# A change to a kernel

A Trainium2 kernel in raw Bass. Each change is traced through the code before it is run; then its result is given, and at the end why.

## The inputs

From the reference program:

~~~python
kernel_name = 'mk_conv_preact_d4_conv_nhwc128_e787d1'
~~~

The reference program's inputs, by name, type and shape:

~~~text
x: float32 [2, 128, 128, 128]
L0_conv_Wq: float32 [128, 128]
L0_conv_bq: float32 [128]
L0_conv_Wk: float32 [128, 128]
L0_conv_bk: float32 [128]
L0_conv_Wv: float32 [128, 128]
L0_conv_bv: float32 [128]
L0_conv_Wp: float32 [128, 128]
L0_conv_bp: float32 [128]
L0_conv_bias_table: float32 [2209, 4]
L1_conv_w1: float32 [128, 128, 16, 2]
L1_conv_w2: float32 [128, 128, 16, 2]
L1_conv_ff_w0: float32 [128, 512]
L1_conv_ff_b0: float32 [512]
L1_conv_ff_w1: float32 [512, 128]
L1_conv_ff_b1: float32 [128]
L1_conv_ln_g: float32 [128]
L1_conv_ln_b: float32 [128]
L2_conv_Wf: float32 [128, 128]
L2_conv_bf: float32 [128]
L2_conv_Wi: float32 [128, 128]
L2_conv_bi: float32 [128]
L2_conv_Wd: float32 [128, 128]
L2_conv_bd: float32 [128]
L2_conv_A_real: float32 [64, 7, 7]
L2_conv_A_imag: float32 [64, 7, 7]
L2_conv_B_real: float32 [64, 7, 7]
L2_conv_B_imag: float32 [64, 7, 7]
L3_conv_W_in: float32 [512, 128]
L3_conv_conv_w: float32 [256, 1, 3, 3]
L3_conv_conv_b: float32 [256]
L3_conv_x_proj_w: float32 [4, 40, 256]
L3_conv_dt_proj_w: float32 [4, 256, 8]
L3_conv_dt_proj_b: float32 [4, 256]
L3_conv_A_logs: float32 [1024, 16]
L3_conv_Ds: float32 [1024]
L3_conv_ln_w: float32 [256]
L3_conv_ln_b: float32 [256]
L3_conv_W_out: float32 [128, 256]
~~~

## The kernel

This version passes the check below. Parts that the changes do not touch are left out, as marked.

~~~python
from contextlib import ExitStack
import numpy as np
import concourse.bass as bass
from concourse import mybir
F32 = mybir.dt.float32
BF16 = mybir.dt.bfloat16
ALU = mybir.AluOpType
ACT = mybir.ActivationFunctionType
AXX = mybir.AxisListType.X
B, HW, C = 2, 128, 128
L = HW * HW
EPS = 1e-5
class Lane:
    def __init__(self, sem):
        self.sem, self.items, self.first = sem, [], []
        self.linked = False
    def do(self, fn, *args, after=(), **kw):
        if self.linked and self.items:
            after = [*after, (self, len(self.items) - 1)]
        self.items.append([fn, args, kw, [*self.first, *after], False])
        self.first = []
        return (self, len(self.items) - 1)
    def number(self):
        self.count, n = [], 0
        for it in self.items:
            n += it[4]
            self.count.append(n)
    def play(self, eng):
        seen = {}
        for fn, args, kw, after, marked in self.items:
# ... lines 31 to 35 left out
            for src, v in need.items():
                if v > seen.get(src, 0):
                    eng.wait_ge(src.sem, v)
# ... lines 39 to 47 left out
class Ring:
    def __init__(self, bufs):
        self.bufs, self.n = bufs, 0
        self.held = [[] for _ in bufs]
    def take(self):
        i = self.n % len(self.bufs)
        self.n += 1
        w, self.held[i] = self.held[i], []
        return i, self.bufs[i], w
class Core:
    def __init__(self, nc, ctx):
        self.nc, self.ctx = nc, ctx
        self.lanes = {}
        for n in ("pe", "act", "dve", "pool", "sp"):
            self.lanes[n] = Lane(ctx.enter_context(nc.semaphore(f"s_{n}")))
        self.chans = []
        self.words = 51600
        self.mem = ctx.enter_context(nc.sbuf_tensor("mem", [128, self.words], F32))
        self.ps = ctx.enter_context(nc.psum_tensor("ps", [128, 8, 512], F32))
        self.low = self.top = 0
        self.nchan = 0
    def chan(self):
        self.nchan += 1
        c = Chan(self.ctx.enter_context(self.nc.semaphore(f"d{self.nchan}")))
        self.chans.append(c)
        return c
    def buf(self, *shape, dt=F32, parts=128):
        n = int(np.prod(shape))
        words = n if dt == F32 else (n + 1) // 2
        assert self.top + words <= self.words, (self.top, words)
        a = self.mem[0:parts, self.top:self.top + words]
        self.top += words
        if dt != F32:
            a = a.bitcast(dt)
        if len(shape) == 2:
            a = a.rearrange("p (a b) -> p a b", a=shape[0])
        elif len(shape) == 3:
            a = a.rearrange("p (a b c) -> p a b c", a=shape[0], b=shape[1])
        return a
    def dma(self, chan, out, in_, after=(), lane="sp"):
        ln = self.lanes[lane]
        eng = {"sp": self.nc.sync, "pool": self.nc.gpsimd, "act": self.nc.scalar}[lane]
        chan.n += 16
        ln.do(lambda o=out, i=in_, s=chan.sem, e=eng: e.dma_start(o, i).then_inc(s, 16), after=after)
        return (chan, chan.n)
# ... lines 93 to 96 left out
        for ln in self.lanes.values():
# ... lines 98 to 100 left out
        for ln in self.lanes.values():
# ... lines 102 to 107 left out
        for ln in self.lanes.values():
# ... lines 109 to 126 left out
    nc, V, S, T = k.nc, k.lanes["dve"], k.lanes["act"], k.lanes["pe"]
    mv, sm = d["mv"], d["sm"]
# ... lines 129 to 141 left out
    t = V.do(nc.vector.scalar_tensor_tensor, out=d["nb"], in0=sm[:, 0:2], scalar=-1.0, in1=d["rs"],
             op0=ALU.mult, op1=ALU.mult, after=[t])
    return t
def first_stats(k, d, xin):
    nc, V = k.nc, k.lanes["dve"]
    ring = Ring([k.buf(4096) for _ in range(4)])
# ... lines 148 to 158 left out
def layer0(k, d, I, xin, xout):
    nc = k.nc
    V, S, T = k.lanes["dve"], k.lanes["act"], k.lanes["pe"]
    ps = k.ps
# ... lines 163 to 171 left out
    scale = 32 ** -0.5
# ... lines 173 to 178 left out
    xnr = Ring([k.buf(9, 8, 16) for _ in range(2)])
    chr_ = [k.chan() for _ in range(NO)]
    held = [[] for _ in range(NO)]
# ... lines 182 to 185 left out
    outr = Ring([k.buf(16, 128) for _ in range(2)])
# ... lines 187 to 199 left out
        w, held[i] = held[i], []
# ... lines 201 to 205 left out
        j, xn, w = xnr.take()
# ... lines 207 to 209 left out
        rs, nb = d["rs"][:, b:b + 1], d["nb"][:, b:b + 1]
        ts = []
# ... lines 212 to 253 left out
        xnr.held[j] = [t for t in tk]
# ... lines 255 to 257 left out
    st = {}
# ... lines 259 to 275 left out
        qi, qt = octs[b, 2 * wi + 1 + t]
# ... lines 277 to 281 left out
        j, tl, w = Tr.take()
# ... lines 283 to 287 left out
        Sp.held[i] = [tm]
        tn = V.do(nc.vector.tensor_scalar, mxc[:, 1:2], mxc[:, 0:1], -1.0, None, ALU.mult, after=[tm])
        st[n] = {"tn": tn, "T": (j, tl), "m": mxc}
# ... lines 291 to 297 left out
        j, tl = u["T"]
        pi, p, w = Pr.take()
# ... lines 300 to 302 left out
        Tr.held[j] = [te]
# ... lines 304 to 306 left out
        pi, p = u["P"]
        i, q, w = PTp.take()
        j, pt, w2 = PTr.take()
# ... lines 310 to 314 left out
        t2 = S.do(nc.scalar.copy, pt[:, 512:1024], q[:, 512:1024], after=[tt, *w2])
        Pr.held[pi] = [tt]
        PTp.held[i] = [t1, t2]
# ... lines 318 to 325 left out
        m, o_, w = wn["O"]
# ... lines 327 to 331 left out
        PTr.held[j] = [tt]
# ... lines 333 to 351 left out
        m, o_, oi, ob, t2 = wn["fin"]
        tt = T.do(nc.tensor.transpose, o_[:, 128:256], ob, d["ident"], after=[t2])
        Osb.held[oi] = [tt]
# ... lines 355 to 357 left out
        t3 = S.do(nc.scalar.activation, ot[:, 128 * t:128 * t + 128], o_[:, 128:256], ACT.Identity,
                  bias=bv4[:, 2:3], after=[tt, *w])
        misc.held[m] = [t3]
# ... lines 361 to 383 left out
    N = len(units) // B
# ... lines 385 to 390 left out
def layer1(k, d, I, xin, xout):
    nc = k.nc
    V, S, T, G_ = k.lanes["dve"], k.lanes["act"], k.lanes["pe"], k.lanes["pool"]
    ps = k.ps
    stats = d["stats2"]
    xn = k.buf(128, 128)
# ... lines 397 to 400 left out
    XT = Ring([k.buf(4, 128) for _ in range(2)])
# ... lines 402 to 408 left out
    t_c = k.dma(c0, idft, I["idft"])
# ... lines 410 to 421 left out
    sqr = Ring([over(512) for _ in range(2)])
    sdr = Ring([over(512) for _ in range(2)])
    yr = Ring([over(512) for _ in range(2)])
    xr = Ring([over(512) for _ in range(4)])
    outr = Ring([over(512) for _ in range(3)])
    cx = [k.chan() for _ in range(4)]
    cin = [k.chan() for _ in range(4)]
    cxr = [k.chan() for _ in range(4)]
    co = [k.chan() for _ in range(3)]
# ... lines 431 to 436 left out
    for b in range(B):
        rs, nb = d["rs"][:, b:b + 1], d["nb"][:, b:b + 1]
        tx = []
# ... lines 440 to 448 left out
        for dr in range(2):
# ... lines 450 to 467 left out
            for g in range(32):
# ... lines 469 to 472 left out
                    tt = T.do(nc.tensor.transpose, p[:, j * 128:(j + 1) * 128], src, d["ident"],
                              after=[*w, *(tx if dr else tx[0:2 * (g // 8) + 2])])
                xi, xt, w2 = XT.take()
# ... lines 476 to 483 left out
            for ky in range(16):
                i, p, w = Gp.take()
                o_ = p[:, 0:256]
# ... lines 487 to 499 left out
            def inverse(g, gi, gt, t_ev):
# ... lines 501 to 507 left out
                else:
                    o_ = hs[:, :, 4 * g:4 * g + 4]
# ... lines 510 to 515 left out
            for g in range(32):
# ... lines 517 to 521 left out
                gi, gt, w2 = gT.take()
# ... lines 523 to 531 left out
        h1p, h2p, mp = Ring(bank[0:3]), Ring(bank[3:5]), Ring(bank[5:8])
# ... lines 533 to 553 left out
        def f2(n):
# ... lines 555 to 560 left out
            j, h2, w2 = h2r.take()
# ... lines 562 to 564 left out
        def f3(n):
            j, h2, ev = u[n]["h2"]
            i, p, w = mp.take()
            tt = T.do(nc.tensor.matmul, p, d["avg"], h2, start=True, stop=True, after=[*w, ev])
            di, dd, w2 = ddr.take()
            t1 = V.do(nc.vector.tensor_tensor, dd, h2, p, ALU.subtract, after=[tt, ev, *w2])
            mp.held[i] = [t1]
            h2r.held[j] = [t1]
            qi, sq, w3 = sqr.take()
# ... lines 574 to 576 left out
        def f4(n):
            qi, sq, t2 = u[n]["sq"]
            i, p, w = mp.take()
            tt = T.do(nc.tensor.matmul, p, d["avg"], sq, start=True, stop=True, after=[*w, t2])
            sqr.held[qi] = [tt]
            si, sd, w2 = sdr.take()
            t1 = V.do(nc.vector.tensor_scalar, sd, p, EPS, None, ALU.add, after=[tt, *w2])
# ... lines 584 to 586 left out
        def f5(n):
            si, sd, t2 = u[n]["sd"]
            di, dd, t1 = u[n]["dd"]
            yi, y, w = yr.take()
            t3 = V.do(nc.vector.reciprocal, sd, sd, after=[t2])
            t4 = V.do(nc.vector.tensor_tensor, y, dd, sd, ALU.mult, after=[t3, *w])
            sdr.held[si] = [t4]
            ddr.held[di] = [t4]
            t5 = V.do(nc.vector.tensor_scalar, y, y, sm[:, 5:6], sm[:, 6:7], ALU.mult, ALU.add, after=[t4])
            xi, x, tl = u[n]["x"]
            oi, o_, w = outr.take()
            t6 = G_.do(nc.gpsimd.tensor_tensor, o_, y, x, ALU.add, after=[t5, tl, *w])
            yr.held[yi] = [t6]
            xr.held[xi] = [t6]
            t7 = V.do(nc.vector.bn_stats, stats[:, b, n * 6:n * 6 + 6], o_, after=[t6])
            ds = k.dma(co[oi], xout[:, b, n * 512:(n + 1) * 512], o_, after=[t6])
# ... lines 603 to 611 left out
def layer2(k, d, I, xin, xout):
    nc = k.nc
    V, S, T, P = k.lanes["dve"], k.lanes["act"], k.lanes["pe"], k.lanes["pool"]
    stats = d["stats2"]
    N = 512
# ... lines 617 to 628 left out
    V.linked = P.linked = True
# ... lines 630 to 640 left out
    for _ in range(2):
# ... lines 642 to 654 left out
    def load(n):
# ... lines 656 to 659 left out
        t1 = k.dma(c[1], s["xc"], xin[:, :, sl], after=fr)
# ... lines 661 to 663 left out
        for b in range(B):
            for h in range(2):
                t3 = k.dma(c[3], s["res"][64 * b:64 * b + 64, h, :], xin[64 * h:64 * h + 64, b, sl], after=fr)
        loads[n] = (t0, t1, t2, t3)
    load(0)
    for n in range(NC):
# ... lines 670 to 672 left out
        for ln in (V, S, T, P):
            ln.first = ln.first + list(fr)
        sp = {}
        for i, (nm, w) in enumerate((("Ar", kern[:, 0, :]), ("Ai", nk[:, 0, :]), ("Br", kern[:, 1, :]),
                                     ("Bi", nk[:, 1, :]))):
# ... lines 678 to 680 left out
        for b in range(B):
            t["xc"] = S.do(nc.scalar.activation, s["xc"][:, b, :], s["xc"][:, b, :], ACT.Identity,
                           bias=d["nb"][:, b:b + 1], scale=d["rs"][:, b:b + 1], after=[t_xc])
# ... lines 684 to 689 left out
        for gi, gn in enumerate(("f", "g", "e")):
            for h in range(2):
# ... lines 692 to 701 left out
                else:
                    ev = S.do(nc.scalar.activation, s[gn][:, h, :], p, ACT.Sigmoid,
                              bias=bg[:, 2 * gi + h:2 * gi + h + 1], after=[tt, t_bg])
# ... lines 705 to 709 left out
        for h in range(2):
            t["xp"] = S.do(nc.scalar.activation, s["xp"][:, h, :], s["xp"][:, h, :], ACT.Identity,
                           bias=pk[:, 2 * h + 1:2 * h + 2], scale=pk[:, 2 * h:2 * h + 1], after=[t_xp, t_pk])
# ... lines 713 to 716 left out
        for h, nm in enumerate(("Ar", "Ai")):
            t["A"] = V.do(nc.vector.tensor_tensor, s["A"][:, h, :], s["u3"], sp[nm][1], ALU.mult, after=[t["u3"]])
# ... lines 719 to 748 left out
        P.do(nc.gpsimd.tensor_tensor, s["w2"][:, 0, :], s["p12"], ii, ALU.mult)
        t["w2"] = P.do(nc.gpsimd.tensor_tensor, s["w2"][:, 1, :], s["m22"], ii, ALU.mult)
        P.do(nc.gpsimd.tensor_tensor, s["w2"][:, 0, :], s["e"][:, 0, :], s["w2"][:, 0, :], ALU.subtract,
             after=[t["w2"]])
        t["Mv"] = P.do(nc.gpsimd.tensor_tensor, s["w2"][:, 1, :], s["e"][:, 1, :], s["w2"][:, 1, :], ALU.add)
# ... lines 754 to 756 left out
        v("b1", "u3", ALU.subtract, "u2", "u3", "u2")
# ... lines 758 to 774 left out
        v("b2", "u2", ALU.subtract, "b2", "b2", "u2")
        v("u1", "a2", ALU.mult, "u3", "a2", "u3")
        v("u2", "a2", ALU.mult, "m2", "a2", "m2")
        v("u2", "b2", ALU.subtract, "u2", "u2", "b2")
# ... lines 779 to 786 left out
        v("b2", "b2", ALU.subtract, "u3", "b2", "u3")
        al = s["u4"].unsqueeze(1).broadcast_to([128, 2, N])
        be = s["b2"].unsqueeze(1).broadcast_to([128, 2, N])
        t["r1"] = V.do(nc.vector.tensor_tensor, s["w2"], s["w2"], al, ALU.mult, after=[t["Mv"], t["u4"]])
        t["r2"] = P.do(nc.gpsimd.tensor_tensor, s["sp"], s["sp"], be, ALU.mult, after=[t["b2"], t["Mv"]])
        if n + 1 < NC:
            load(n + 1)
        t["r3"] = P.do(nc.gpsimd.tensor_tensor, s["w2"], s["w2"], s["sp"], ALU.add, after=[t["r1"], t["r2"]])
        oi, o_, w = outs.take()
        t["o"] = P.do(nc.gpsimd.tensor_tensor, o_, s["w2"], s["res"], ALU.add, after=[t["r3"], tr, *w])
        for h in range(2):
            t["st"] = V.do(nc.vector.bn_stats, d["statp"][:, h, n * 6:n * 6 + 6], o_[:, h, :], after=[t["o"]])
        for b in range(B):
            for h in range(2):
                td = k.dma(couts[oi], xout[64 * h:64 * h + 64, b, n * N:(n + 1) * N],
                           o_[64 * b:64 * b + 64, h, :], after=[t["o"]])
        outs.held[oi] = [t["st"], td]
        done[n % 2] = [t["st"], t["o"], t["xp"], tt]
    V.linked = P.linked = False
    mvp = k.buf(2, 2)
    for h in range(2):
        ta = V.do(nc.vector.bn_aggr, mvp[:, h, :], d["statp"][:, h, :], after=[t["st"]])
    for b in range(B):
        for h in range(2):
            tt = T.do(nc.tensor.matmul, bank[4][64 * h:64 * h + 64, 2 * b:2 * b + 2],
                      d["ident"][:, 64 * b:64 * b + 64], mvp[:, h, :], start=True, stop=True,
                      after=[ta, *pr.held[0]])
    return V.do(nc.vector.tensor_copy, d["mv"].rearrange("p a b -> p (a b)"), bank[4][:, 0:4], after=[tt])
def layer3(k, d, I, xin, xout):
    nc = k.nc
    V, S, T, P = k.lanes["dve"], k.lanes["act"], k.lanes["pe"], k.lanes["pool"]
    ps = k.ps
    U, Y = d["U"], d["Y"]
# ... lines 820 to 822 left out
    c0 = k.chan()
# ... lines 824 to 830 left out
    for st in strips.bufs:
        t_z = V.do(nc.vector.memset, st, 0.0)
    craw = [k.chan() for _ in range(2)]
    u1 = Ring([k.buf(4, 32, 32) for _ in range(2)])
    u2 = Ring([k.buf(4, 32, 32) for _ in range(2)])
    cu1 = [k.chan() for _ in range(2)]
    cu2 = [k.chan() for _ in range(2)]
    pr = Ring([ps[:, i, :] for i in range(8)])
    rl = {}
    order = [(b, g) for b in range(B) for g in range(4)]
    def load1(n):
# ... lines 842 to 845 left out
        rl[n] = (i, rw, o, r1 - r0, k.dma(craw[i], rw[:, o:o + r1 - r0, :].rearrange("p a b -> p (a b)"),
                                          xin[:, b, r0 * 128:r1 * 128], after=w))
    load1(0)
    for n, (b, g) in enumerate(order):
        i, rw, o, nr, ld = rl.pop(n)
        j, st, w = strips.take()
        if g in (0, 3) and n > 1:
            t_z = V.do(nc.vector.memset, st[:, 0 if g == 0 else 33, :], 0.0, after=w)
        tn = S.do(nc.scalar.activation, st[:, o:o + nr, 1:129], rw[:, o:o + nr, :], ACT.Identity,
                  bias=d["nb"][:, b:b + 1], scale=d["rs"][:, b:b + 1], after=[ld, *w, t_z])
        raws.held[i] = [tn]
        if n + 1 < len(order):
            load1(n + 1)
        for h in range(2):
            a1, o1, w1 = u1.take()
            a2, o2, w2 = u2.take()
            for r4 in range(8):
                pi, p, wp_ = pr.take()
                for tap in range(9):
                    dy, dx = tap // 3, tap % 3
                    tt = T.do(nc.tensor.matmul, p.rearrange("p (r c) -> p r c", r=4),
                              cwb[:, tap, h * 128:(h + 1) * 128],
                              st[:, 4 * r4 + dy:4 * r4 + dy + 4, dx:dx + 128],
                              start=(tap == 0), stop=(tap == 8), after=[*wp_, tn, t_cw, t_z])
                ev = S.do(nc.scalar.activation, o1[:, :, 4 * r4:4 * r4 + 4, :],
                          p.rearrange("p (r a c) -> p a r c", r=4, a=4), ACT.Silu,
                          bias=cb[:, h:h + 1], after=[tt, *w1])
                pr.held[pi] = [ev]
            for a in range(4):
                ln, eng = (V, nc.vector) if a % 2 else (P, nc.gpsimd)
                t_c = ln.do(eng.tensor_copy, o2[:, a, :, :], o1[:, a, :, :].rearrange("p r c -> p c r"),
                            after=[ev, *w2])
                if a == 2:
                    t_c2 = t_c
            d1 = k.dma(cu1[a1], U[0, b, h, :, g * 4096:(g + 1) * 4096], o1.rearrange("p a r c -> p (a r c)"),
                       after=[ev])
            d2 = k.dma(cu2[a2], U[1, b, h].rearrange("p (a q l) -> p a q l", a=4, q=4)[:, :, g, :],
                       o2.rearrange("p a r c -> p a (r c)"), after=[t_c, t_c2])
            u1.held[a1] = [t_c, t_c2, d1]
            u2.held[a2] = [d2]
# ... lines 886 to 897 stand in the diff
    R1 = k.buf(TL)
    Mb = k.buf(TL, dt=BF16)
    S3r = Ring([k.buf(TL, dt=BF16) for _ in range(2)])
# ... lines 901 to 928 stand in the diff
        if first:
            i, bufs, w = par.take()
            k.dma(cpar[i], bufs[0].rearrange("p a b -> p (a b)"), I["xproj"][kk], after=w)
            k.dma(cpar[i], bufs[1][96:104, :], I["dtw"][kk], after=w)
            tp = k.dma(cpar[i], bufs[2].rearrange("p a b -> p (a b)"), I["par"][kk], after=w)
            ta = S.do(nc.scalar.activation, bufs[3], bufs[2][:, :, 0:16], ACT.Exp, after=[tp, *w])
            ta = V.do(nc.vector.tensor_scalar, bufs[3], bufs[3], -1.0, None, ALU.mult, after=[ta])
            parn[b, kk] = (i, bufs, tp, ta)
        e["par"] = parn[b, kk]
        i, u, w = ur.take()
# ... lines 939 to 966 stand in the diff
                tt = T.do(nc.tensor.matmul, p[:, q * 512:(q + 1) * 512], dtw[96:104, h * 128:(h + 1) * 128],
# ... lines 968 to 1004 stand in the diff
            t = S.do(nc.scalar.activation, a[:, h, :], de[:, h, :], ACT.Exp, scale=A[:, h, m:m + 1],
                     after=[td, ta, *w])
        r["dA"] = (j, a, t)
        qi, dq, tq = e["du"]
        bj, bb, tb = r["B"]
        j, q, w = dBu.take()
        t2 = P.do(nc.gpsimd.tensor_tensor, q, dq, bb.unsqueeze(1).broadcast_to([128, 2, TL]), ALU.mult,
                  after=[tq, tb, *w])
        Bb.held[bj] = [t2]
        r["dBu"] = (j, q, t2)
# ... lines 1015 to 1020 stand in the diff
        r = E[it]
# ... lines 1022 to 1108 stand in the diff
    lnp = k.buf(2, 2)
    c0 = k.chan()
# ... lines 1111 to 1217 stand in the diff
    with ExitStack() as ctx:
        k = Core(nc, ctx)
        d = {}
        d["grp"] = k.buf(128)
        d["ident"] = k.buf(128)
        d["avg"] = k.buf(128)
        d["rs"] = k.buf(2)
        d["nb"] = k.buf(2)
        d["mv"] = k.buf(2, 2)
        d["sm"] = k.buf(8)
        d["stats"] = k.buf(2, 192)
# ... lines 1229 to 1235 stand in the diff
        d["t_const"] = k.dma(cc, d["avg"], I["avg"])
        k.low = k.top
        t = first_stats(k, d, xin)
        t = norm_params(k, d, d["stats"], [t])
        x = xin
        fns = LAYERS
        for n, lay in enumerate(layers):
            k.phase()
            y = out if n == len(layers) - 1 else scratch[n % 2]
            t = fns[lay](k, d, I, x, y)
            if n < len(layers) - 1:
                k.phase()
                norm_params(k, d, d["stats"], [t], aggregate=lay != 2)
            x = y
        k.play()
def _rel_index():
    q = np.arange(256)
    o, cb, r, c = np.meshgrid(np.arange(4), np.arange(2), np.arange(8), np.arange(16), indexing="ij")
    rk, ck = (8 * o + r).ravel(), (16 * cb + c).ravel()
    rq, cq = 8 + q // 32, q % 32
    return (47 * (rq[:, None] - rk + 23) + cq[:, None] - ck + 23) % (47 * 47)
def _lay(inputs):
    g = {n: np.asarray(a) for n, a in inputs.items()}
    f = np.float32
    I = {"x": np.ascontiguousarray(g["x"].transpose(3, 0, 1, 2).reshape(128, B, L))}
    for n in "qkvp":
        I["w" + n] = np.ascontiguousarray(g[f"L0_conv_W{n}"].T)
    I["b0"] = np.stack([g[f"L0_conv_b{n}"] for n in "qkvp"], 1)
    t = g["L0_conv_bias_table"].T[:, _rel_index()]
    I["rel"] = np.ascontiguousarray(t.reshape(4, 2, 128, 1024).transpose(2, 1, 0, 3).reshape(128, 8192))
    a = np.arange(128)
    I["grp"] = (a[:, None] // 4 == a // 4).astype(f) / 4
    I["ident"] = np.eye(128, dtype=f)
    I["avg"] = np.full((128, 128), 1 / 128, f)
    I["wf"] = np.ascontiguousarray(np.stack([g[f"L1_conv_w{n}"].transpose(0, 2, 3, 1) for n in (1, 2)])
                                   .reshape(2, 128, 4096))
    y, m = np.arange(128), np.arange(16)
    th = 2 * np.pi * ((y[:, None] * m) % 128) / 128
    n_ = 128 ** -0.5
    I["dft"] = (np.stack([np.sin(th), np.cos(th), -np.sin(th)], 2).reshape(128, 48) * n_).astype(f)
    w = np.where(m == 0, 1.0, 2.0) * n_
    I["idft"] = np.stack([w * np.cos(th), -w * np.sin(th)], 2).reshape(128, 32).T.astype(f)
    I["ff0"] = g["L1_conv_ff_w0"]
    I["ff1"] = g["L1_conv_ff_w1"].reshape(4, 128, 128).transpose(1, 0, 2).reshape(128, 512)
    I["b1"] = np.concatenate([g["L1_conv_ff_b0"].reshape(4, 128).T] +
                             [g["L1_conv_" + n][:, None] for n in ("ff_b1", "ln_g", "ln_b")], 1)
    I["wg"] = np.concatenate([g[f"L2_conv_W{n}"] for n in "fid"], 1)
    bg = [g[f"L2_conv_b{n}"][64 * h:64 * h + 64] for n in "fid" for h in range(2)]
    I["bg"] = np.stack([np.concatenate([v, v]) for v in bg], 1)
    kern = np.zeros((128, 4, 2, 64), f)
    for i, n in enumerate("AB"):
        re, im = (g[f"L2_conv_{n}_{p}"].reshape(64, 49).T[:, None, :] for p in ("real", "imag"))
        kern[0:49, i], kern[64:113, i] = re, im
        kern[0:49, 2 + i], kern[64:113, 2 + i] = im, re
    I["kern"] = kern.reshape(128, 512)
    p, q = np.arange(49) // 7, np.arange(49) % 7
    u = np.arange(128)
    ph = (u[None, :, None] * (60 + p)[:, None, None] + u[None, None, :] * (60 + q)[:, None, None]) % 128
    ph = (2 * np.pi * ph / 128).reshape(49, L)
    basis = np.zeros((128, L), f)
    basis[0:49], basis[64:113] = np.cos(ph), np.sin(ph)
    I["basis"] = basis
    win = g["L3_conv_W_in"].T
    I["winx"], I["winz"] = win[:, 0:256], win[:, 256:512]
# ... lines 1300 to 1316 stand in the diff
def _build(nc, arrays, layers=(0, 1, 2, 3)):
    I = {n[3:]: nc.dram_tensor(n, a.shape, mybir.dt.from_np(a.dtype), kind="ExternalInput").ap()
         for n, a in arrays.items()}
    out = nc.dram_tensor("out_dram", (128, B, L), F32, kind="ExternalOutput").ap()
    scratch = [nc.dram_tensor(f"scr{i}", (128, B, L), F32).ap() for i in range(2)]
    program(nc, I, I["x"], scratch, out, layers)
def kernel(**inputs):
    import concourse.bacc as _bacc
    from concourse.bass_utils import run_bass_kernel_spmd as _run
    arrays = {f"in_{n}": np.ascontiguousarray(a) for n, a in _lay(inputs).items()}
    nc = _bacc.Bacc("TRN2", target_bir_lowering=False, num_devices=1)
    _build(nc, arrays)
    r = _run(nc, [arrays], core_ids=[0])
    return np.ascontiguousarray(r.results[0]["out_dram"].reshape(128, B, HW, HW).transpose(1, 2, 3, 0))
~~~

## The check

Each version is built for the chip and then run in the instruction-level simulator with its race detector on. The run must end, and the outputs must be finite and agree with the reference within bounds. A version can fail by a data race, a semaphore race, a deadlock, NaN or inf, wrong values, a read of memory that it has not written, or a refusal by the build. The simulator fills memory that was never written with NaN and refuses most reads of bytes that still belong to an earlier tile.

## Change 1, to the kernel above

~~~diff
--- before.py
+++ after.py
@@ -886,12 +886,15 @@
         strips.held[j] = [tt]
     k.phase()
     TL = 1024
-    NCH = L // TL
-    selw = k.buf(32, 128, dt=BF16)
+    NCH, NB = L // TL, TL // 128
+    selw = k.buf(16, 128, dt=BF16)
     c0 = k.chan()
     t_sel = k.dma(c0, selw.rearrange("p a b -> p (a b)"), I["sel"])
-    par = Ring([(k.buf(2, 104), k.buf(256), k.buf(2, 18), k.buf(2, 16)) for _ in range(2)])
+    par = Ring([(k.buf(2, 120), k.buf(256), k.buf(2, 18), k.buf(2, 16)) for _ in range(2)])
     cpar = [k.chan() for _ in range(2)]
+    dsum = k.buf(2, 4)
+    cds = k.chan()
+    t_ds = k.dma(cds, dsum.rearrange("p a b -> p (a b)"), I["ds"])
     ur = Ring([k.buf(2, TL) for _ in range(2)])
     cu = [k.chan() for _ in range(2)]
     X = k.buf(TL)
@@ -901,28 +904,28 @@
     dl = Ring([k.buf(2, TL) for _ in range(2)])
     du = Ring([k.buf(2, TL) for _ in range(2)])
     tmp = k.buf(2, TL)
-    Bb = Ring([k.buf(TL) for _ in range(2)])
-    Cb = Ring([k.buf(TL) for _ in range(3)])
-    dA = Ring([k.buf(2, TL) for _ in range(2)])
-    dBu = Ring([k.buf(2, TL) for _ in range(2)])
-    hr = Ring([k.buf(2, TL) for _ in range(2)])
-    hcr = Ring([k.buf(2, TL) for _ in range(2)])
-    yo = Ring([k.buf(2, TL) for _ in range(1)])
-    yp = Ring([k.buf(2, TL) for _ in range(1)])
+    CT = Ring([k.buf(NB, 24) for _ in range(2)])
+    Bb = Ring([k.buf(TL) for _ in range(3)])
+    dA = Ring([k.buf(2, TL) for _ in range(3)])
+    dBu = Ring([k.buf(2, TL) for _ in range(3)])
+    hr = Ring([k.buf(2, TL) for _ in range(3)])
+    accr = Ring([k.buf(NB, 256) for _ in range(2)])
+    cacc, cy = [k.chan() for _ in range(2)], [k.chan() for _ in range(2)]
     state = k.buf(2, 16)
-    cy, cyp = [k.chan() for _ in range(1)], [k.chan() for _ in range(1)]
     pp = Ring([ps[:, 0:2, :].rearrange("p a b -> p (a b)"), ps[:, 2:4, :].rearrange("p a b -> p (a b)")])
-    yps = ps[:, 4:8, :].rearrange("p (h a) b -> p h (a b)", h=2)
+    hT = Ring([ps[:, 4 + i, :].rearrange("p (j c) -> p j c", j=2) for i in range(4)])
     chunks = []
     for b in range(B):
-        for kk in (0, 2, 1, 3):
+        for kk in range(4):
             cs = range(NCH) if kk < 2 else range(NCH - 1, -1, -1)
             chunks += [(b, kk, c, n == 0) for n, c in enumerate(cs)]
     C_ = {}
     held_X, held_M, held_tmp = [], [], []
     parn = {}
-    y_free = [[]]
     y_done = {}
+    for o in range(2):
+        t_D = V.do(nc.vector.tensor_tensor, dsum[:, :, o:o + 1], dsum[:, :, o:o + 1], dsum[:, :, o + 2:o + 3],
+                   ALU.add, after=[t_ds])
     def fetch(n):
         b, kk, c, first = chunks[n]
         e = C_[n] = {}
@@ -939,28 +942,47 @@
         for h in range(2):
             t = k.dma(cu[i], u[:, h, :], U[kk % 2, b, h, :, c * TL:(c + 1) * TL], after=w)
         e["u"] = (i, u, t)
+    def y_rows(b, kk, c):
+        return Y[kk % 2, b, c * TL:(c + 1) * TL, :].rearrange("(j p) d -> p j d", p=128)
     def prep(n):
+        b, kk, c, first = chunks[n]
         e = C_[n]
         pi, (xp, dtw, pc, A), tp, ta = e["par"]
         ui, u, tu = e["u"]
+        ai, acc, w_acc = accr.take()
+        if kk >= 2:
+            t_acc = k.dma(cacc[ai], acc, y_rows(b, kk, c), after=[*w_acc, y_done[b, kk - 2, c]])
         i, p, w = pp.take()
         for q in range(2):
             for h in range(2):
-                tt = T.do(nc.tensor.matmul, p[0:104, q * 512:(q + 1) * 512], xp[:, h, :],
+                tt = T.do(nc.tensor.matmul, p[0:120, q * 512:(q + 1) * 512], xp[:, h, :],
                           u[:, h, q * 512:(q + 1) * 512], start=(h == 0), stop=(h == 1), after=[*w, tu, tp])
-        tX = S.do(nc.scalar.copy, X[0:104, :], p[0:104, :], after=[tt, *held_X])
-        pp.held[i] = [tX]
+        tX = S.do(nc.scalar.copy, X[0:120, :], p[0:120, :], after=[tt, *held_X])
         si, S3, w3 = S3r.take()
-        t1 = S.do(nc.scalar.copy, S3[0:96, :], X[0:96, :], after=[tX, *w3])
-        t2 = P.do(nc.gpsimd.tensor_tensor, R1[0:96, :], X[0:96, :], S3[0:96, :], ALU.subtract, after=[t1, *held_M])
-        t3 = S.do(nc.scalar.copy, Mb[0:96, :], R1[0:96, :], after=[t2, *held_M])
-        t4 = P.do(nc.gpsimd.tensor_tensor, R1[64:96, :], R1[64:96, :], Mb[64:96, :], ALU.subtract, after=[t3])
-        t5 = S.do(nc.scalar.copy, S3[32:64, :], Mb[32:64, :], after=[t3, t2])
-        t6 = S.do(nc.scalar.copy, S3[64:96, :], R1[64:96, :], after=[t4])
-        e["S3"] = (si, S3, [t5, t6])
-        held_M[:] = [t5, t6]
+        t1 = S.do(nc.scalar.copy, S3[0:96, :], p[0:96, :], after=[*w3])
+        pp.held[i] = [t1]
+        yield
+        t2 = V.do(nc.vector.tensor_tensor, R1[64:96, :], X[64:96, :], S3[64:96, :], ALU.subtract,
+                  after=[t1, tX, *held_M])
+        t3 = S.do(nc.scalar.copy, Mb[64:96, :], R1[64:96, :], after=[t2, *held_M])
+        t4 = V.do(nc.vector.tensor_tensor, S3[32:64, :], X[32:64, :], S3[32:64, :], ALU.subtract, after=[t1, tX])
+        yield
+        t5 = V.do(nc.vector.tensor_tensor, S3[64:96, :], R1[64:96, :], Mb[64:96, :], ALU.subtract,
+                  after=[t3, t2])
+        e["S3"] = (si, S3, [t1, t4, t5])
+        held_M[:] = [t5]
+        yield
+        i, p, w = pp.take()
+        for j in range(NB):
+            tt = T.do(nc.tensor.transpose, p[:, 24 * j:24 * j + 24], X[96:120, j * 128:(j + 1) * 128],
+                      d["ident"][96:120, 96:120], after=[*w, tX])
+        ci, ct, w = CT.take()
+        t6 = S.do(nc.scalar.copy, ct.rearrange("p a b -> p (a b)"), p[:, 0:24 * NB], after=[tt, *w])
+        pp.held[i] = [t6]
+        e["CT"] = (ci, ct, t6)
+        t_ct = tt
+        yield
         di, de, wd = dl.take()
-        qi, dq, wq_ = du.take()
         for h in range(2):
             i, p, w = pp.take()
             for q in range(2):
@@ -968,37 +990,58 @@
                           X[96:104, q * 512:(q + 1) * 512], start=True, stop=True, after=[*w, tX])
             bias = pc[:, h, 16:17]
             t7 = S.do(nc.scalar.activation, tmp[:, h, :], p, ACT.Abs, bias=bias, after=[tt, *held_tmp])
-            t8 = S.do(nc.scalar.activation, de[:, h, :], p, ACT.Relu, bias=bias, after=[tt, *wd])
+            t8 = V.do(nc.vector.tensor_scalar, de[:, h, :], p, bias, 0.0, ALU.add, ALU.max, after=[tt, t7, *wd])
             pp.held[i] = [t8]
-        held_X[:] = [tt, t2]
+            yield
+        held_X[:] = [tt, t2, t4, t_ct]
         t9 = S.do(nc.scalar.activation, tmp, tmp, ACT.Exp, scale=-1.0, after=[t7])
         t10 = S.do(nc.scalar.activation, tmp, tmp, ACT.Ln, bias=1.0, after=[t9])
+        yield
         t11 = P.do(nc.gpsimd.tensor_tensor, de, de, tmp, ALU.add, after=[t10, t8])
+        held_tmp[:] = [t11]
+        yield
+        qi, dq, wq_ = du.take()
         t12 = P.do(nc.gpsimd.tensor_tensor, dq, de, u, ALU.mult, after=[t11, tu, *wq_])
-        held_tmp[:] = [t11]
         e["dl"], e["du"] = (di, de, t11), (qi, dq, t12)
+        last_u = [t12, tt]
+        yield
+        if kk < 2:
+            for h in range(2):
+                t13 = S.do(nc.scalar.mul, tmp[:, h, :], u[:, h, :], dsum[:, h, kk:kk + 1], after=[t11, t_D, tu])
+            for g in range(2):
+                yield
+                i, p, w = pp.take()
+                for j in range(4):
+                    for h in range(2):
+                        tt = T.do(nc.tensor.transpose, p[:, j * 256 + h * 128:j * 256 + h * 128 + 128],
+                                  tmp[:, h, (4 * g + j) * 128:(4 * g + j + 1) * 128], d["ident"], after=[*w, t13])
+                t_acc = S.do(nc.scalar.copy, acc[:, 4 * g:4 * g + 4, :].rearrange("p a b -> p (a b)"), p,
+                             after=[tt, *w_acc])
+                pp.held[i] = [t_acc]
+            held_tmp[:] = [t11, tt]
+            last_u.append(t13)
+        ur.held[ui] = last_u
+        e["acc"] = (ai, acc, t_acc)
+        e["acc_t"] = [t_acc] * NB
     iters = [(n, m) for n in range(len(chunks)) for m in range(16)]
     E = {}
     def bc(it):
         n, m = iters[it]
-        e = C_[n]
-        si, S3, ts = e["S3"]
-        r = E[it] = {}
-        for nm, ring, row in (("B", Bb, m), ("C", Cb, 16 + m)):
-            i, p, w = pp.take()
-            for q in range(2):
-                tt = T.do(nc.tensor.matmul, p[:, q * 512:(q + 1) * 512], selw[0:96, row, :],
-                          S3[0:96, q * 512:(q + 1) * 512], start=True, stop=True, after=[*w, *ts, t_sel])
-            j, o_, w2 = ring.take()
-            ev = S.do(nc.scalar.copy, o_, p, after=[tt, *w2])
-            pp.held[i] = [ev]
-            r[nm] = (j, o_, ev)
+        si, S3, ts = C_[n]["S3"]
+        i, p, w = pp.take()
+        for q in range(2):
+            tt = T.do(nc.tensor.matmul, p[:, q * 512:(q + 1) * 512], selw[0:96, m, :],
+                      S3[0:96, q * 512:(q + 1) * 512], start=True, stop=True, after=[*w, *ts, t_sel])
+        j, o_, w2 = Bb.take()
+        ev = S.do(nc.scalar.copy, o_, p, after=[tt, *w2])
+        pp.held[i] = [ev]
+        E[it] = {"B": (j, o_, ev)}
         if m == 15:
             S3r.held[si] = [tt]
     def ex(it):
         n, m = iters[it]
         e, r = C_[n], E[it]
-        _, (xp, dtw, pc, A), tp, ta = e["par"]
+        pi, (xp, dtw, pc, A), tp, ta = e["par"]
         di, de, td = e["dl"]
         j, a, w = dA.take()
         for h in range(2):
@@ -1015,6 +1058,8 @@
         if m == 15:
             dl.held[di] = [t]
             du.held[qi] = [t2]
+            par.held[pi] = [t]
+    st_t = {}
     def scan(it):
         n, m = iters[it]
         b, kk, c, first = chunks[n]
@@ -1022,87 +1067,64 @@
         j, a, ta = r["dA"]
         i, q, tq = r["dBu"]
         hj, hb, w = hr.take()
-        step = 1 if kk < 2 else -1
+        step, end = (1, TL - 1) if kk < 2 else (-1, 0)
         for h in range(2):
             t = V.do(nc.vector.tensor_tensor_scan, hb[:, h, ::step], a[:, h, ::step], q[:, h, ::step],
                      0.0 if first else state[:, h, m:m + 1], ALU.mult, ALU.add, after=[ta, tq, *w, *st_t.get(m, [])])
         dA.held[j] = [t]
         dBu.held[i] = [t]
-        end = TL - 1 if kk < 2 else 0
-        r["h"] = (hj, hb, t)
-        r["end"] = end
-    st_t = {}
+        r["h"] = (hj, hb, t, end)
     def outp(it):
         n, m = iters[it]
-        r = E[it]
-        hj, hb, t = r["h"]
-        end = r["end"]
+        b, kk, c, first = chunks[n]
+        e, r = C_[n], E.pop(it)
+        hj, hb, t, end = r["h"]
+        ci, ct, t_ct = e["CT"]
+        ai, acc, t_acc = e["acc"]
         ts = V.do(nc.vector.tensor_copy, state[:, :, m:m + 1], hb[:, :, end:end + 1], after=[t])
         st_t[m] = [ts]
-        cj, cc, tc_ = r["C"]
-        gj, hc, w = hcr.take()
-        ln, eng = (P, nc.gpsimd) if m in POOLC else (V, nc.vector)
-        t2 = ln.do(eng.tensor_tensor, hc, hb, cc.unsqueeze(1).broadcast_to([128, 2, TL]), ALU.mult,
-                   after=[t, tc_, *w])
-        Cb.held[cj] = [t2]
-        hr.held[hj] = [t2, ts]
-        r["hc"] = (gj, hc, t2)
-    POOLC = (3, 7, 11, 15)
-    def acc(it):
-        n, m = iters[it]
-        b, kk, c, first = chunks[n]
-        r, e = E.pop(it), C_[n]
-        gj, hc, t2 = r["hc"]
-        for h in range(2):
-            for q in range(2):
-                tt = T.do(nc.tensor.matmul, yps[:, h, q * 512:(q + 1) * 512], d["ident"],
-                          hc[:, h, q * 512:(q + 1) * 512], start=(m == 0), stop=(m == 15),
-                          after=[t2, *y_free[0]])
-        hcr.held[gj] = [tt]
+        for g in range(NB // 2):
+            i, p, w = hT.take()
+            for j in range(2):
+                for h in range(2):
+                    l0 = (2 * g + j) * 128
+                    tt = T.do(nc.tensor.transpose, p[:, j, h * 128:(h + 1) * 128], hb[:, h, l0:l0 + 128],
+                              d["ident"], after=[*w, t])
+            for j in range(2):
+                q = 2 * g + j
+                ty = V.do(nc.vector.scalar_tensor_tensor, out=acc[:, q, :], in0=p[:, j, :],
+                          scalar=ct[:, q, 8 + m:9 + m], in1=acc[:, q, :], op0=ALU.mult, op1=ALU.add,
+                          after=[tt, t_ct, e["acc_t"][q]])
+                e["acc_t"][q] = ty
+            hT.held[i] = [ty]
+        hr.held[hj] = [tt, ts]
         if m == 15:
-            pi, (xp, dtw, pc, A), tp, ta = e["par"]
-            ui, u, tu = e["u"]
-            oi, o_, w = yo.take()
-            for h in range(2):
-                t3 = V.do(nc.vector.scalar_tensor_tensor, out=o_[:, h, :], in0=u[:, h, :],
-                          scalar=pc[:, h, 17:18], in1=yps[:, h, :], op0=ALU.mult, op1=ALU.add,
-                          after=[tt, *w])
-            y_free[0] = [t3]
-            ur.held[ui] = [t3]
-            par.held[pi] = [t3, tt, r["dA"][2]]
-            dst = Y[kk % 2, b]
-            if kk >= 2:
-                qi, prev, w = yp.take()
-                for h in range(2):
-                    tl = k.dma(cyp[qi], prev[:, h, :], dst[h, :, c * TL:(c + 1) * TL],
-                               after=[*w, y_done[b, kk - 2, c]])
-                t3 = P.do(nc.gpsimd.tensor_tensor, o_, o_, prev, ALU.add, after=[t3, tl])
-                yp.held[qi] = [t3]
-            for h in range(2):
-                td = k.dma(cy[oi], dst[h, :, c * TL:(c + 1) * TL], o_[:, h, :], after=[t3])
+            CT.held[ci] = [ty]
+            td = k.dma(cy[ai], y_rows(b, kk, c), acc, after=[ty])
             y_done[b, kk, c] = td
-            yo.held[oi] = [td]
+            accr.held[ai] = [td]
     NI = len(iters)
     fetch(0)
-    prep(0)
+    for _ in prep(0):
+        pass
     fetch(1)
-    for s in range(NI + 4):
-        if 0 <= s - 3 < NI:
-            acc(s - 3)
+    going = None
+    for s in range(NI + 3):
         if s < NI:
             n, m = iters[s]
-            if m == 8 and n + 1 < len(chunks):
-                prep(n + 1)
+            if m == 2 and n + 1 < len(chunks):
+                going = prep(n + 1)
+            if going is not None:
+                next(going, None)
             bc(s)
         if 0 <= s - 1 < NI:
             ex(s - 1)
         if 0 <= s - 2 < NI:
             scan(s - 2)
-            outp(s - 2)
         if 0 <= s - 3 < NI:
-            n, m = iters[s - 3]
-            if m == 15 and n + 2 < len(chunks):
-                fetch(n + 2)
+            outp(s - 3)
+        if s < NI and m == 15 and n + 2 < len(chunks):
+            fetch(n + 2)
     k.phase()
     wz = k.buf(256)
     wo = k.buf(2, 128)
@@ -1111,107 +1133,101 @@
     k.dma(c0, wz, I["winz"])
     k.dma(c0, wo.rearrange("p a b -> p (a b)"), I["wout"])
     t_c = k.dma(c0, lnp.rearrange("p a b -> p (a b)"), I["lnp"])
-    Y1 = [k.buf(128, 128) for _ in range(2)]
-    cY1 = [k.chan() for _ in range(2)]
     N = 512
-    xr = Ring([k.buf(N) for _ in range(4)])
+    xr = Ring([k.buf(N) for _ in range(6)])
     xnr = Ring([k.buf(N) for _ in range(2)])
-    yr = Ring([k.buf(2, N) for _ in range(4)])
-    sqr = Ring([k.buf(2, N) for _ in range(2)])
-    zr = Ring([k.buf(2, N) for _ in range(3)])
-    sdr = Ring([k.buf(N) for _ in range(2)])
-    outr = Ring([k.buf(N) for _ in range(2)])
-    cx, cyr, co = [k.chan() for _ in range(4)], [k.chan() for _ in range(4)], [k.chan() for _ in range(2)]
+    yr = Ring([k.buf(4, 256) for _ in range(5)])
+    y2r = Ring([k.buf(4, 256) for _ in range(4)])
+    bsr = Ring([(k.buf(4, 6), k.buf(4, 2), k.buf(4)) for _ in range(3)])
+    gr = Ring([k.buf(2, N) for _ in range(3)])
+    zr = Ring([k.buf(2, N) for _ in range(5)])
+    outr = Ring([k.buf(N) for _ in range(3)])
+    cx, cyr = [k.chan() for _ in range(6)], [k.chan() for _ in range(5)]
+    cy2, co = [k.chan() for _ in range(4)], [k.chan() for _ in range(3)]
     bk = [ps[:, i, :] for i in range(8)]
-    mp, zp, op = Ring(bk[0:3]), Ring(bk[3:6]), Ring(bk[6:8])
-    y_last = []
-    for b in range(B):
+    tp_, zp, op = Ring(bk[0:4]), Ring(bk[4:6]), Ring(bk[6:8])
+    u = {}
+    def g0(n):
+        b, r = n // 32, n % 32
+        i, x, w = xr.take()
+        tx = k.dma(cx[i], x, xin[:, b, r * N:(r + 1) * N], after=w)
+        j, y, w = yr.take()
+        ty = k.dma(cyr[j], y, Y[0, b, r * N:(r + 1) * N, :].rearrange("(a p) d -> p a d", p=128), after=w)
+        j2, y2, w = y2r.take()
+        ty2 = k.dma(cy2[j2], y2, Y[1, b].rearrange("(w h) d -> w h d", h=128)[:, 4 * r:4 * r + 4, :], after=w)
+        u[n] = {"x": (i, x, tx), "y": (j, y, ty), "y2": (j2, y2, ty2)}
+    def g1(n):
+        e, b = u[n], n // 32
+        i, x, tx = e["x"]
+        j, y, ty = e["y"]
+        j2, y2, ty2 = e["y2"]
+        t1 = P.do(nc.gpsimd.tensor_tensor, y, y, y2, ALU.add, after=[ty, ty2])
+        y2r.held[j2] = [t1]
+        e["y1"] = t1
+        q, xn, w = xnr.take()
+        t2 = V.do(nc.vector.tensor_scalar, xn, x, d["rs"][:, b:b + 1], d["nb"][:, b:b + 1], ALU.mult, ALU.add,
+                  after=[tx, *w])
+        zi, z, w = zr.take()
         for h in range(2):
-            tY = k.dma(cY1[h], Y1[h].rearrange("p a b -> p (a b)"), Y[1, b, h], after=y_last)
-            y_last2 = tY
-            if h == 0:
-                tY0 = tY
-        u = {}
-        def g0(n):
-            i, x, w = xr.take()
-            tx = k.dma(cx[i], x, xin[:, b, n * N:(n + 1) * N], after=w)
-            j, y, w = yr.take()
-            for h in range(2):
-                ty = k.dma(cyr[j], y[:, h, :], Y[0, b, h, :, n * N:(n + 1) * N], after=w)
-            u[n] = {"x": (i, x, tx), "y": (j, y, ty)}
-        def g1(n):
-            i, x, tx = u[n]["x"]
-            j, y, ty = u[n]["y"]
-            for h in range(2):
-                yv = y[:, h, :].rearrange("p (r w) -> p r w", r=4)
-                t1 = V.do(nc.vector.tensor_tensor, yv, yv,
-                          Y1[h][:, :, 4 * n:4 * n + 4].rearrange("p w r -> p r w"), ALU.add, after=[ty, tY0, tY])
-            u[n]["y1"] = t1
-            q, xn, w = xnr.take()
-            t2 = S.do(nc.scalar.activation, xn, x, ACT.Identity, bias=d["nb"][:, b:b + 1],
-                      scale=d["rs"][:, b:b + 1], after=[tx, *w])
-            zi, z, w = zr.take()
-            for h in range(2):
-                m, p, w2 = zp.take()
-                tt = T.do(nc.tensor.matmul, p, wz[:, h * 128:(h + 1) * 128], xn, start=True, stop=True,
-                          after=[t2, *w2, t_c])
-                t3 = S.do(nc.scalar.activation, z[:, h, :], p, ACT.Silu, after=[tt, *w])
-                zp.held[m] = [t3]
-            xnr.held[q] = [tt]
-            u[n]["z"] = (zi, z, t3)
-        def g2(n):
-            j, y, ty = u[n]["y"]
-            m, p, w = mp.take()
-            for h in range(2):
-                tt = T.do(nc.tensor.matmul, p, d["avg"], y[:, h, :], start=(h == 0), stop=(h == 1),
-                          after=[u[n]["y1"], *w])
-            for h in range(2):
-                t1 = V.do(nc.vector.scalar_tensor_tensor, out=y[:, h, :], in0=p, scalar=-0.5, in1=y[:, h, :],
-                          op0=ALU.mult, op1=ALU.add, after=[tt])
-            mp.held[m] = [t1]
-            qi, sq, w = sqr.take()
-            t2 = S.do(nc.scalar.activation, sq, y, ACT.Square, after=[t1, *w])
-            u[n]["sq"] = (qi, sq, t2)
-            u[n]["yd"] = t1
-        def g3(n):
-            qi, sq, t2 = u[n]["sq"]
-            m, p, w = mp.take()
-            for h in range(2):
-                tt = T.do(nc.tensor.matmul, p, d["avg"], sq[:, h, :], start=(h == 0), stop=(h == 1), after=[t2, *w])
-            sqr.held[qi] = [tt]
-            si, sd, w = sdr.take()
-            t1 = V.do(nc.vector.tensor_scalar, sd, p, 0.5, EPS, ALU.mult, ALU.add, after=[tt, *w])
-            mp.held[m] = [t1]
-            t2 = S.do(nc.scalar.activation, sd, sd, ACT.Sqrt, after=[t1])
-            t3 = V.do(nc.vector.reciprocal, sd, sd, after=[t2])
-            j, y, ty = u[n]["y"]
-            zi, z, tz = u[n]["z"]
-            t4 = P.do(nc.gpsimd.tensor_tensor, y, y, sd.unsqueeze(1).broadcast_to([128, 2, N]), ALU.mult,
-                      after=[t3, u[n]["yd"], t2])
-            sdr.held[si] = [t4]
-            for h in range(2):
-                t5 = V.do(nc.vector.tensor_scalar, y[:, h, :], y[:, h, :], lnp[:, h, 0:1], lnp[:, h, 1:2],
-                          ALU.mult, ALU.add, after=[t4, t_c])
-            t6 = V.do(nc.vector.tensor_tensor, z, z, y, ALU.mult, after=[t5, tz])
-            yr.held[j] = [t6]
-            m, p, w = op.take()
-            for h in range(2):
-                tt = T.do(nc.tensor.matmul, p, wo[:, h, :], z[:, h, :], start=(h == 0), stop=(h == 1),
-                          after=[t6, *w])
-            zr.held[zi] = [tt]
-            oi, o_, w = outr.take()
-            xi, x, tx = u[n]["x"]
-            t7 = V.do(nc.vector.tensor_tensor, o_, x, p, ALU.add, after=[tt, *w])
-            op.held[m] = [t7]
-            xr.held[xi] = [t7]
-            td = k.dma(co[oi], xout[:, b, n * N:(n + 1) * N], o_, after=[t7])
-            outr.held[oi] = [td]
-            u[n]["end"] = t7
-        for s in range(32 + 3):
-            for lag, f in ((0, g0), (1, g1), (2, g2), (3, g3)):
-                if 0 <= s - lag < 32:
-                    f(s - lag)
-        y_last = [u[31]["y1"]]
+            m, p, w2 = zp.take()
+            tt = T.do(nc.tensor.matmul, p, wz[:, h * 128:(h + 1) * 128], xn, start=True, stop=True,
+                      after=[t2, *w2, t_c])
+            t3 = S.do(nc.scalar.activation, z[:, h, :], p, ACT.Silu, after=[tt, *w])
+            zp.held[m] = [t3]
+        xnr.held[q] = [tt]
+        e["z"] = (zi, z, t3)
+    def g2(n):
+        e = u[n]
+        j, y, ty = e["y"]
+        si, (bs, mv, sd), w = bsr.take()
+        for a in range(4):
+            t1 = V.do(nc.vector.bn_stats, bs[:, a, :], y[:, a, :], after=[e["y1"], *w])
+        for a in range(4):
+            t1 = V.do(nc.vector.bn_aggr, mv[:, a, :], bs[:, a, :], after=[t1])
+        t1 = V.do(nc.vector.tensor_scalar, sd, mv[:, :, 1], EPS, None, ALU.add, after=[t1])
+        t1 = S.do(nc.scalar.activation, sd, sd, ACT.Sqrt, after=[t1])
+        t1 = V.do(nc.vector.reciprocal, sd, sd, after=[t1])
+        e["st"] = (si, mv, sd, t1)
+    def g3(n):
+        e = u[n]
+        j, y, ty = e["y"]
+        si, mv, sd, t1 = e["st"]
+        for a in range(4):
+            t2 = V.do(nc.vector.tensor_scalar, y[:, a, :], y[:, a, :], mv[:, a, 0:1], sd[:, a:a + 1],
+                      ALU.subtract, ALU.mult, after=[t1])
+        bsr.held[si] = [t2]
+        gi, g, wg_ = gr.take()
+        for h in range(2):
+            m, p, w = tp_.take()
+            for a in range(4):
+                tt = T.do(nc.tensor.transpose, p[:, a * 128:(a + 1) * 128], y[:, a, h * 128:(h + 1) * 128],
+                          d["ident"], after=[t2, *w])
+            t3 = S.do(nc.scalar.activation, g[:, h, :], p, ACT.Identity, bias=lnp[:, h, 1:2],
+                      scale=lnp[:, h, 0:1], after=[tt, t_c, *wg_])
+            tp_.held[m] = [t3]
+        yr.held[j] = [tt]
+        zi, z, tz = e["z"]
+        t4 = P.do(nc.gpsimd.tensor_tensor, z, z, g, ALU.mult, after=[t3, tz])
+        gr.held[gi] = [t4]
+        e["g"] = t4
+    def g4(n):
+        e, b = u.pop(n), n // 32
+        zi, z, tz = e["z"]
+        m, p, w = op.take()
+        for h in range(2):
+            tt = T.do(nc.tensor.matmul, p, wo[:, h, :], z[:, h, :], start=(h == 0), stop=(h == 1),
+                      after=[e["g"], *w])
+        zr.held[zi] = [tt]
+        oi, o_, w = outr.take()
+        xi, x, tx = e["x"]
+        t7 = V.do(nc.vector.tensor_tensor, o_, x, p, ALU.add, after=[tt, *w])
+        op.held[m] = [t7]
+        xr.held[xi] = [t7]
+        outr.held[oi] = [k.dma(co[oi], xout[:, b, (n % 32) * N:(n % 32 + 1) * N], o_, after=[t7])]
+    for s in range(64 + 4):
+        for lag, f in ((4, g4), (3, g3), (2, g2), (1, g1), (0, g0)):
+            if 0 <= s - lag < 64:
+                f(s - lag)
     return None
 LAYERS = {0: layer0, 1: layer1, 2: layer2, 3: layer3}
 def program(nc, I, xin, scratch, out, layers=(0, 1, 2, 3)):
@@ -1229,7 +1245,7 @@
         d["stats2"] = d["stats"]
         d["statp"] = d["stats"]
         d["U"] = nc.dram_tensor("U", (2, B, 2, 128, L), F32).ap()
-        d["Y"] = nc.dram_tensor("Y", (2, B, 2, 128, L), F32).ap()
+        d["Y"] = nc.dram_tensor("Y", (2, B, L, 256), F32).ap()
         cc = k.chan()
         k.dma(cc, d["grp"], I["grp"])
         k.dma(cc, d["ident"], I["ident"])
@@ -1300,17 +1316,21 @@
     I["convw"] = g["L3_conv_conv_w"].reshape(256, 9).T.reshape(2304)
     half = lambda v: v.reshape(2, 128, *v.shape[1:])
     I["convb"] = half(g["L3_conv_conv_b"]).T
-    xp = g["L3_conv_x_proj_w"].transpose(0, 2, 1)
-    xp = np.concatenate([xp[:, :, 8:40]] * 3 + [xp[:, :, 0:8]], 2)
-    I["xproj"] = xp.reshape(4, 2, 128, 104).transpose(0, 2, 1, 3).reshape(4, 128, 208)
+    xp = np.zeros((4, 256, 120), f)
+    pw = g["L3_conv_x_proj_w"].transpose(0, 2, 1)
+    for q in range(3):
+        xp[:, :, 32 * q:32 * q + 16] = pw[:, :, 8:24]
+    xp[:, :, 96:104], xp[:, :, 104:120] = pw[:, :, 0:8], pw[:, :, 24:40]
+    I["xproj"] = xp.reshape(4, 2, 128, 120).transpose(0, 2, 1, 3).reshape(4, 128, 240)
+    I["ds"] = g["L3_conv_Ds"].reshape(4, 2, 128).transpose(2, 1, 0).reshape(128, 8)
     I["dtw"] = g["L3_conv_dt_proj_w"].transpose(0, 2, 1)
     par = np.concatenate([g["L3_conv_A_logs"].reshape(4, 256, 16), g["L3_conv_dt_proj_b"].reshape(4, 256, 1),
                           g["L3_conv_Ds"].reshape(4, 256, 1)], 2)
     I["par"] = par.reshape(4, 2, 128, 18).transpose(0, 2, 1, 3).reshape(4, 128, 36)
-    sel = np.zeros((128, 32, 128), mybir.dt.np(BF16))
-    for r in range(32):
+    sel = np.zeros((128, 16, 128), mybir.dt.np(BF16))
+    for r in range(16):
         sel[[r, 32 + r, 64 + r], r, :] = 1
-    I["sel"] = sel.reshape(128, 4096)
+    I["sel"] = sel.reshape(128, 2048)
     I["lnp"] = np.stack([half(g["L3_conv_ln_w"]), half(g["L3_conv_ln_b"])], 2).transpose(1, 0, 2).reshape(128, 4)
     I["wout"] = g["L3_conv_W_out"].T.reshape(2, 128, 128).transpose(1, 0, 2).reshape(128, 256)
     return I
~~~

### Trace

**Step 1. The diff, in its order.**
- Constants: `NB = 8`, `selw` halves to 16 rows, `par` grows to 120 columns, and `dsum` is new on channel `cds`.
- Rings: `CT` x2, `Bb` x3, `dA`/`dBu`/`hr` x3, `accr` x2 with `cacc` and `cy`. `Cb`, `hcr`, `yo` and `yp` go. PSUM banks 4-7 become the ring `hT`. Chunk order becomes kk = 0, 1, 2, 3.
- `prep` becomes a generator. It takes an `accr` slot, splits B on VectorE, transposes dt and C into `CT`, and builds the D·u term in `acc`.
- `bc` handles B only; `ex` sets `par.held`; `scan` is slightly reordered.
- `outp` transposes h, accumulates into `acc`, and stores at m = 15. The driver loop has new lags.
- The last phase uses transposed Y with `bn_stats`, five stages and new rings.
- The DRAM shape of Y changes, as do the host arrays `xproj`, `ds` and `sel`.

**Step 2. Space and host layout.** Middle phase in words: selw 1024, par 1128, dsum 8, ur 4096, X/R1 2048, Mb and S3r 1536, dl/du 8192, tmp 2048, CT 384, Bb 3072, dA/dBu/hr 18432, accr 4096, state 32. The sum is 46096. The persistent buffers shown add about 800 against 51600, so it fits. `xproj` places B at 0-15, 32-47 and 64-79, with zeros behind each, dt at 96-103 and C at 104-119. The transpose of X[96:120] therefore puts C for state m in column 8+m, and `ct[:, q, 8 + m:9 + m]` reads that column. `dsum[p, h, o]` becomes Ds[o]+Ds[o+2]; directions o and o+2 share U and the Y rows, so adding it once is right.

**Step 3. B split.** S3[0:32] holds hi(B). t4 writes X-hi into 32-63. t2, t3 and t5 form the third part in 64-95. `t1` lists no matmul wait, which raises the question of whether it reads unfinished PSUM. The preceding ACT item tX waited on `tt`, and ScalarE is strict FIFO, so t1 starts later still. `pp.held[i] = [t1]` comes after tX on that queue. In the next prep t2 rewrites R1, which t3 read; t5 waited on t3 and stands in `held_M`. X is guarded by `[tt, t2, t4, t_ct]`. Closed.

**Step 4. Softplus and PSUM banks.** t7 (ScalarE) and t8 (VectorE) read the same `p`. The Trainium skill's PSUM page says two engines reading one bank and quadrant collide. `after=[tt, t7, *wd]` orders them. t8 reads `bias` from `pc` with no `tp` in its list, but T waited on `tp` for the xproj matmul, tX followed that, and the dt matmul `tt` followed tX. `tensor_scalar` has one PSUM tensor input and a pointer scalar, which is legal. For `hT`, four one-bank slots are held by `ty`; each transpose is 128 columns within its bank, and `scalar_tensor_tensor` has one PSUM tensor input. The CT transposes fill 192 columns of one bank.

**Step 5. Can a yield split a `pp` take from its `held`?** The xproj part takes, sets `pp.held[i] = [t1]`, then yields. The CT part sets `[t6]` before its yield. The dt loop sets `[t8]` before its yield. The D loop yields before its take. Closed. The generator needs at most 12 `next` calls, from m = 2 to m = 13, so `e["acc"]` and `e["CT"]` exist before the next chunk needs them.

**Step 6. `accr` by hand.** `prep(0)` takes slot 0, w = []. `prep(1)` takes slot 1 at s = 2. `prep(2)` is created at s = 18 (n = 1, m = 2), and in that same trip `next(going, None)` runs it to its first yield, past `ai, acc, w_acc = accr.take()`. This is slot 0 again.

When is slot 0's `held` filled for chunk 0? `accr.held[ai] = [td]` runs in `outp(it)` with m = 15, that is it = 15, called as `outp(s - 3)` at s = 18. In the loop body that call stands below `next(going, None)`. The take at s = 18 therefore finds the empty list left by chunk 0's own take, and `w_acc` is [].

The later assignment rebinds `self.held[0]`, so the captured list does not change. `[td]` of chunk 0 is handed to `prep(4)` at s = 50, again before chunk 2's store is recorded. In general s = 16n+2 does the take for chunk n+1, and s-3 = 16n-1 is (n-1, 15), so every chunk from 2 on has this off-by-one.

**Step 7. Does something else order the accesses?** For chunk 2, kk = 0, the write is `t_acc = S.do(nc.scalar.copy, acc[:, 4 * g:4 * g + 4, :]..., after=[tt, *w_acc])`, with `tt` a TensorE transpose. The earlier access is `td = k.dma(cy[ai], y_rows(b, kk, c), acc, after=[ty])`, a DMA reading the same SBUF bytes. Inside the chunk loop a wait on `cy[0]` occurs only through `w_acc` or `y_done[b, kk - 2, c]`, and the latter is used only for kk >= 2. The transposes wait on `t13`, `t11`, `t_D` and `tu`, none of which depends on `td`. Chunk 2's u load was issued by `fetch(2)` at s = 15, before `td`. The Trainium skill's DMA page says the completion semaphore is what gives order. The VectorE accumulations of chunk 0 are ordered, because chunk 2's t2 and t8 follow them on that engine and feed the copy. The store's read of `acc` has nothing ordering it against chunk 2's overwrite.

**Step 8. The kk >= 2 chunks.** The load `k.dma(cacc[ai], acc, ..., after=[*w_acc, y_done[...]])` for chunk n+1 enters the SP queue ahead of chunk n-1's store, with a `w_acc` one generation old. At chunk 33 or later it can land in `acc` while VectorE still adds chunk n-1's last state. That would also damage values, but it comes later than chunk 2.

**Step 9. `cy` semaphores.** With that wait stale, `w_acc` puts no order between chunk 2's store and chunk 0's store on `cy[0]`. If nothing else orders them, a later `y_done` wait could be met by increments of two stores, a possible semaphore race. The first `y_done` wait on `cy[0]` is in `prep(33)`, long after chunk 2's copy.

**Step 10. Other rings.** S3r: take at 16n+2, held set by `bc` at 16n-1. CT: take on the fourth `next`, s = 16n+5, after the outp at 16n+2. dl/du: held at s = 16n, taken later. ur: held when prep ends at m = 13 or sooner, taken by fetch at m = 15. Bb, dA, dBu and hr: three slots, held one trip after the take. State: `outp(n-1, m)` records `st_t[m]` fifteen trips before `scan(n, m)` reads it. All close.

**Step 11. Last phase.** yr has five slots: take at step n, held by `g3(n-5)` at n-2. zr has five: take at n+1, held by `g4(n-5)` at n-1. xr has six, with release at n-2. Y[1] rows (w h) at h = 4r+a match Y[0] rows (4r+a)*128+p. Closed.

**Step 12. Weighing.** The fault met first is the overwrite of `acc` slot 0 by chunk 2's ScalarE copy, unordered with the DMA store of chunk 0 from the same bytes. The missing edge is fixed by program order, so it is absent on every schedule. The possible semaphore ambiguity and the kk >= 2 overwrite follow later. The forecast is a data race.

Verdict before the run: it fails with a data race (chance of passing: 4 in 100).

### Result

The version failed with a data race.

~~~text
RaceCondition: Single-core race (core 0)
WRITE(mem) without proper synchronization with prior op READ(mem) that updates d60 to 16, but this WRITE only waited on d60 >= 0. The prior op is SDMA packets on HWDGE queue of SP (qSPDynamicHW) engines 0,1,2,3,4,5,6,7,8,9,10,11,12,13,14,15 (#721 on engine 0).
Prior Instruction I-185202 :  SP DMACopy wait:S[s_dve]>=6439 out=[dt.float32@Y_set:[[256, 128], [32768, 8], [1, 256]]] in=[dt.float32@mem_set+42752:[[51600, 128], [256, 8], [1, 256]]] queue=qSPDynamicHW mode=Copy oob_is_err=True cce_op=AluOpType.bypass single_packet=False ant_dge_precooked=True  update:S[d60]+=16
Current Instruction I-90415 : ACT TensorCopy wait:S[s_pe]>=6385 out=[dt.float32@mem_set+42752:[[51600, 128], [1, 1024]]] in=[dt.float32@ps_set:[[4096, 128], [1, 1024]]]  update:S[s_act]++1
~~~

## Trying a fix

Steps 6 and 7 found it: the prior read of `mem_set+42752` is chunk 0's store, raising d60 (`cy[0]`) to 16; the ACT copy is chunk 2's `t_acc`, waiting on d60 >= 0. Starting `prep` at m = 3 puts `accr.take()` after `outp` records `td`.

~~~diff
--- before.py
+++ after.py
@@ -1113,5 +1113,5 @@
         if s < NI:
             n, m = iters[s]
-            if m == 2 and n + 1 < len(chunks):
+            if m == 3 and n + 1 < len(chunks):
                 going = prep(n + 1)
             if going is not None:
~~~

The take moves to s = 16n+3, one trip after `outp` sets `accr.held`, so copies and loads wait for the store, and successive `cy` stores are ordered. The twelve `next` calls now end at m = 14, before the next chunk needs `acc`; `CT`, `dl` and `du` are only taken later. No space is added and every wait names an earlier item, so a deadlock is unlikely. A hidden later fault remains the risk. Chance of passing: 88 in 100.

The patched version passed the check.

The patched version passed, which confirms that the missing wait was the fault reported. It was not run on a chip. The patch cures the fault at its root: the release now precedes the take for every chunk. It gives up one trip of the preparation's head start. Moving `ai, acc, w_acc = accr.take()`, together with the `if kk >= 2:` load that uses its three names, below the first `yield` in `prep` would be another place, not run.

## Why change 1 failed

The deciding rule is the code's own: a ring's `take()` hands over only what `held` contains at that moment. The Trainium skill's DMA page adds that a transfer is settled only at its full semaphore count. Before the change, `yo.take()` and `yo.held[oi] = [td]` stood in one call of `acc`, so each take followed the previous release. A chip would be exposed too, since the copy may overwrite bytes that the store is still reading. That is not run.

The trace in hindsight. The forecast was right, and steps 6 and 7 decided it. The space sum of step 2, 46096 words, recounts correctly.

Step 8 is false in "At chunk 33 or later": kk = 2 starts at chunk 32, whose load waits only on the stores of chunks 28 and 15, so chunk 30's `acc` is already exposed.

Step 9 looks only at `y_done`. Chunk 4's copy already waits for 16 on `cy[0]`.

The failing run reported neither the overwrite of step 8 nor the possible ambiguity of step 9. The patched version has neither, since `w_acc` then holds the slot's preceding store.

To carry over. When a software-pipelined loop takes a ring slot in one stage and fills `held` in a lagged stage, compare the exact trip and the position inside the trip of the take and of the release for that slot's previous user.
